# Row-table transposes moved into the histogram phase, PSUM banks reassigned in the preamble, and the dense phases cut into seven chunks

A Trainium2 kernel in raw Bass, reviewed for correctness before it was run.

## The reference

~~~python
import numpy as np
import jax
import jax.numpy as jnp
def _softmax(x, axis=-1):
    return jax.nn.softmax(x, axis=axis)
def _gelu(x):
    return jax.nn.gelu(x, approximate=True)
def _silu(x):
    return jax.nn.silu(x)
def _sigmoid(x):
    return jax.nn.sigmoid(x)
def _layernorm(x, axis=-1, eps=1e-05):
    m = jnp.mean(x, axis=axis, keepdims=True)
    v = jnp.var(x, axis=axis, keepdims=True)
    return (x - m) / jnp.sqrt(v + eps)
def _scatter_add(tgt, idx, src, axis=0):
    return tgt.at[idx].add(src)
def _segment_sum(src, seg, n):
    return jax.ops.segment_sum(src, seg, n)
kernel_name = 'mk_gnn_preln_d1_gnn_r32_bf7e59'
def setup_inputs(seed: int=0):
    np.random.seed(seed)
    _w = jnp.asarray
    def _rec_inputs():
        import jax
        import jax.numpy as jnp
        _gk = jax.random.key(seed)
        x = -0.000202 + 1 * jax.random.normal(jax.random.fold_in(_gk, 1), (3125, 128), jnp.float32)
        _s = jax.random.randint(jax.random.fold_in(_gk, 2), (50000,), 0, 3125, jnp.int32)
        _d = jax.random.randint(jax.random.fold_in(_gk, 3), (50000,), 0, 3125, jnp.int32)
        _loop = jnp.arange(3125, dtype=jnp.int32)
        src = jnp.concatenate([_s, _d, _loop])
        dst = jnp.concatenate([_d, _s, _loop])
        _o = jnp.argsort(dst, stable=True)
        src = src[_o]
        dst = dst[_o]
        return (x, src, dst)
    x, src, dst = _rec_inputs()
    def _L0_gnn_setup():
        import jax, jax.numpy as jnp
        import numpy as np
        N, E, D, H, L, FF = (50000, 15625, 128, 8, 2, 512)
        HD = D // H
        def _layernorm(x, g, b):
            mu = jnp.mean(x, axis=-1, keepdims=True)
            var = jnp.mean(jnp.square(x - mu), axis=-1, keepdims=True)
            return (x - mu) * jax.lax.rsqrt(var + 1e-05) * g + b
        def _forward(edge_index, x, Wq, bq, Wk, bk, Wv, bv, Wo, bo, Wpos, bpos, Wdeg, bdeg, ln1_g, ln1_b, ln2_g, ln2_b, W1, b1, W2, b2):
            n = x.shape[0]
            loops = jnp.arange(n, dtype=edge_index.dtype)
            src = jnp.concatenate([edge_index[0], loops])
            dst = jnp.concatenate([edge_index[1], loops])
            scale = np.float32(np.sqrt(HD))
            for l in range(L):
                xn = _layernorm(x, ln1_g[l], ln1_b[l])
                deg = jax.ops.segment_sum(jnp.ones_like(src, dtype=x.dtype), src, num_segments=n)
                deg = (deg - deg.mean()) / (jnp.std(deg, ddof=1) + 1e-06)
                pos = xn @ Wpos[l] + bpos[l] + deg[:, None] * Wdeg[l][0] + bdeg[l]
                xp = xn + pos
                q = (xp @ Wq[l] + bq[l]).reshape(n, H, HD)
                k = (xp @ Wk[l] + bk[l]).reshape(n, H, HD)
                v = (xp @ Wv[l] + bv[l]).reshape(n, H, HD)
                att = jnp.einsum('ehd,ehd->eh', q[dst], k[src]) / scale
                att = jnp.nan_to_num(jnp.clip(att, -50.0, 50.0), nan=0.0, posinf=50.0, neginf=-50.0)
                m = jax.ops.segment_max(att, dst, num_segments=n)
                ex = jnp.exp(att - m[dst])
                s = jax.ops.segment_sum(ex, dst, num_segments=n)
                alpha = ex / (s[dst] + 1e-16)
                msg = (v[src] * alpha[:, :, None]).reshape(-1, D)
                aggr = jax.ops.segment_sum(msg, dst, num_segments=n)
                x = x + (aggr @ Wo[l] + bo[l])
                h = jax.nn.gelu(_layernorm(x, ln2_g[l], ln2_b[l]) @ W1[l] + b1[l], approximate=False)
                x = x + (h @ W2[l] + b2[l])
            return x
        key = jax.random.key(seed)
        ks = jax.random.split(key, 16)
        inp = {'x': jax.random.normal(ks[0], (N, D), jnp.float32), 'edge_index': jax.random.randint(ks[1], (2, E), 0, N, jnp.int32)}
        def w(k, shape, fan_in):
            return jax.random.normal(k, shape, jnp.float32) / np.float32(np.sqrt(fan_in))
        inp['Wq'] = w(ks[2], (L, D, D), D)
        inp['Wk'] = w(ks[3], (L, D, D), D)
        inp['Wv'] = w(ks[4], (L, D, D), D)
        inp['Wo'] = w(ks[5], (L, D, D), D)
        inp['Wpos'] = w(ks[6], (L, D, D), D)
        inp['Wdeg'] = w(ks[7], (L, 1, D), 1)
        inp['W1'] = w(ks[8], (L, D, FF), D)
        inp['W2'] = w(ks[9], (L, FF, D), FF)
        for name, shape in [('bq', (L, D)), ('bk', (L, D)), ('bv', (L, D)), ('bo', (L, D)), ('bpos', (L, D)), ('bdeg', (L, D)), ('ln1_b', (L, D)), ('ln2_b', (L, D)), ('b1', (L, FF)), ('b2', (L, D))]:
            inp[name] = jnp.zeros(shape, jnp.float32)
        inp['ln1_g'] = jnp.ones((L, D), jnp.float32)
        inp['ln2_g'] = jnp.ones((L, D), jnp.float32)
        return inp
    _L0_gnn_all = _L0_gnn_setup()
    _L0_gnn_in = {k: v for k, v in _L0_gnn_all.items() if k in ('Wq', 'bq', 'Wk', 'bk', 'Wv', 'bv', 'Wo', 'bo', 'Wpos', 'bpos', 'Wdeg', 'bdeg', 'ln1_g', 'ln1_b', 'ln2_g', 'ln2_b', 'W1', 'b1', 'W2', 'b2')}
    del _L0_gnn_all
    return {'x': x, 'src': src, 'dst': dst, 'L0_gnn_Wq': _L0_gnn_in['Wq'], 'L0_gnn_bq': _L0_gnn_in['bq'], 'L0_gnn_Wk': _L0_gnn_in['Wk'], 'L0_gnn_bk': _L0_gnn_in['bk'], 'L0_gnn_Wv': _L0_gnn_in['Wv'], 'L0_gnn_bv': _L0_gnn_in['bv'], 'L0_gnn_Wo': _L0_gnn_in['Wo'], 'L0_gnn_bo': _L0_gnn_in['bo'], 'L0_gnn_Wpos': _L0_gnn_in['Wpos'], 'L0_gnn_bpos': _L0_gnn_in['bpos'], 'L0_gnn_Wdeg': _L0_gnn_in['Wdeg'], 'L0_gnn_bdeg': _L0_gnn_in['bdeg'], 'L0_gnn_ln1_g': _L0_gnn_in['ln1_g'], 'L0_gnn_ln1_b': _L0_gnn_in['ln1_b'], 'L0_gnn_ln2_g': _L0_gnn_in['ln2_g'], 'L0_gnn_ln2_b': _L0_gnn_in['ln2_b'], 'L0_gnn_W1': _L0_gnn_in['W1'], 'L0_gnn_b1': _L0_gnn_in['b1'], 'L0_gnn_W2': _L0_gnn_in['W2'], 'L0_gnn_b2': _L0_gnn_in['b2']}
def reference(x, src, dst, L0_gnn_Wq, L0_gnn_bq, L0_gnn_Wk, L0_gnn_bk, L0_gnn_Wv, L0_gnn_bv, L0_gnn_Wo, L0_gnn_bo, L0_gnn_Wpos, L0_gnn_bpos, L0_gnn_Wdeg, L0_gnn_bdeg, L0_gnn_ln1_g, L0_gnn_ln1_b, L0_gnn_ln2_g, L0_gnn_ln2_b, L0_gnn_W1, L0_gnn_b1, L0_gnn_W2, L0_gnn_b2):
    import jax
    import jax.numpy as jnp
    def _L0_gnn_ref(x, edge_index, Wq, bq, Wk, bk, Wv, bv, Wo, bo, Wpos, bpos, Wdeg, bdeg, ln1_g, ln1_b, ln2_g, ln2_b, W1, b1, W2, b2):
        import jax, jax.numpy as jnp
        import numpy as np
        N, E, D, H, L, FF = (50000, 15625, 128, 8, 2, 512)
        HD = D // H
        def _layernorm(x, g, b):
            mu = jnp.mean(x, axis=-1, keepdims=True)
            var = jnp.mean(jnp.square(x - mu), axis=-1, keepdims=True)
            return (x - mu) * jax.lax.rsqrt(var + 1e-05) * g + b
        def _forward(edge_index, x, Wq, bq, Wk, bk, Wv, bv, Wo, bo, Wpos, bpos, Wdeg, bdeg, ln1_g, ln1_b, ln2_g, ln2_b, W1, b1, W2, b2):
            n = x.shape[0]
            loops = jnp.arange(n, dtype=edge_index.dtype)
            src = jnp.concatenate([edge_index[0], loops])
            dst = jnp.concatenate([edge_index[1], loops])
            scale = np.float32(np.sqrt(HD))
            for l in range(L):
                xn = _layernorm(x, ln1_g[l], ln1_b[l])
                deg = jax.ops.segment_sum(jnp.ones_like(src, dtype=x.dtype), src, num_segments=n)
                deg = (deg - deg.mean()) / (jnp.std(deg, ddof=1) + 1e-06)
                pos = xn @ Wpos[l] + bpos[l] + deg[:, None] * Wdeg[l][0] + bdeg[l]
                xp = xn + pos
                q = (xp @ Wq[l] + bq[l]).reshape(n, H, HD)
                k = (xp @ Wk[l] + bk[l]).reshape(n, H, HD)
                v = (xp @ Wv[l] + bv[l]).reshape(n, H, HD)
                att = jnp.einsum('ehd,ehd->eh', q[dst], k[src]) / scale
                att = jnp.nan_to_num(jnp.clip(att, -50.0, 50.0), nan=0.0, posinf=50.0, neginf=-50.0)
                m = jax.ops.segment_max(att, dst, num_segments=n)
                ex = jnp.exp(att - m[dst])
                s = jax.ops.segment_sum(ex, dst, num_segments=n)
                alpha = ex / (s[dst] + 1e-16)
                msg = (v[src] * alpha[:, :, None]).reshape(-1, D)
                aggr = jax.ops.segment_sum(msg, dst, num_segments=n)
                x = x + (aggr @ Wo[l] + bo[l])
                h = jax.nn.gelu(_layernorm(x, ln2_g[l], ln2_b[l]) @ W1[l] + b1[l], approximate=False)
                x = x + (h @ W2[l] + b2[l])
            return x
        return _forward(edge_index, x, Wq, bq, Wk, bk, Wv, bv, Wo, bo, Wpos, bpos, Wdeg, bdeg, ln1_g, ln1_b, ln2_g, ln2_b, W1, b1, W2, b2)
    edge_index = jnp.stack([src, dst])
    h = jnp.maximum(_layernorm(x, axis=-1), 0.0)
    x = x + _L0_gnn_ref(h, edge_index, L0_gnn_Wq, L0_gnn_bq, L0_gnn_Wk, L0_gnn_bk, L0_gnn_Wv, L0_gnn_bv, L0_gnn_Wo, L0_gnn_bo, L0_gnn_Wpos, L0_gnn_bpos, L0_gnn_Wdeg, L0_gnn_bdeg, L0_gnn_ln1_g, L0_gnn_ln1_b, L0_gnn_ln2_g, L0_gnn_ln2_b, L0_gnn_W1, L0_gnn_b1, L0_gnn_W2, L0_gnn_b2)
    return x
_drawn_inputs = setup_inputs
def setup_inputs(seed=0):
    import zlib
    import numpy as np
    out = dict(_drawn_inputs(seed))
    spreads = {'L0_gnn_bq': (0.0, 0.1),
     'L0_gnn_bk': (0.0, 0.1),
     'L0_gnn_bv': (0.0, 0.1),
     'L0_gnn_bo': (0.0, 0.1),
     'L0_gnn_bpos': (0.0, 0.1),
     'L0_gnn_bdeg': (0.0, 0.1),
     'L0_gnn_ln1_g': (1.0, 0.2),
     'L0_gnn_ln1_b': (0.0, 0.1),
     'L0_gnn_ln2_g': (1.0, 0.2),
     'L0_gnn_ln2_b': (0.0, 0.1),
     'L0_gnn_b1': (0.0, 0.1),
     'L0_gnn_b2': (0.0, 0.1)}
    factors = {}
    for name, (base, spread) in spreads.items():
        noise = np.random.default_rng([zlib.crc32(name.encode()), seed]).standard_normal(out[name].shape)
        drawn = base * np.exp(spread * noise) if base else spread * noise
        out[name] = jnp.asarray(drawn.astype(out[name].dtype))
    for name, factor in factors.items():
        out[name] = (out[name] * factor).astype(out[name].dtype)
    return out
~~~

## The kernel before

This version passed the check below.

Parts that the change does not touch are left out, as marked.

~~~python
from contextlib import ExitStack
import numpy as np
import concourse.bass as bass
from concourse import mybir
F32 = mybir.dt.float32
BF16 = mybir.dt.bfloat16
I32 = mybir.dt.int32
U32 = mybir.dt.uint32
U8 = mybir.dt.uint8
ALU = mybir.AluOpType
ACT = mybir.ActivationFunctionType
AX = mybir.AxisListType.X
ENG = mybir.EngineType
P = 128
N, D, H, L, FF = 3125, 128, 8, 2, 512
HD = D // H
E = 103125
BLOCKS = -(-N // P)
NP = BLOCKS * P
TAIL = N - (BLOCKS - 1) * P
TILES = -(-E // P)
G = 4
RING = 4
STEPS = TILES - 1 + BLOCKS
ROUNDS = -(-STEPS // (G * RING))
GROUPS = ROUNDS * RING
STEPS_P = GROUPS * G
PADS = STEPS_P - STEPS
TILES_P = STEPS_P - (BLOCKS - 1)
SC = -(-(STEPS_P + G * RING) // P)
TC = -(-TILES_P // P)
FC = FF // P
STEP_CONSTS = 6
CONSTS = 15
KV = 2 * D
AGG = D + H
CB = 4
CHUNK_SIZES = (2, 3, 4, 4, 4, 4, 2, 2)
CHUNKS = [(sum(CHUNK_SIZES[:c]), size) for c, size in enumerate(CHUNK_SIZES)]
NCH = len(CHUNKS)
LO = 64
HI = NP // LO
POOL_ROUNDS = 3
LAG_LN2, LAG_W1, LAG_W2, LAG_LN1, LAG_QKV, LAG_Q = 1, 1, 2, 2, 3, 4
HT = 52
HSTEPS = -(-TILES // HT)
HE = HSTEPS * HT
W_POS, W_QKV, W_O, W_1, W_2 = 0, D, 4 * D, 5 * D, 5 * D + FF
W_COLS = W_2 + FC * D
V_G1, V_B1, V_G2, V_B2, V_POS, V_DEG, V_FF = range(W_COLS, W_COLS + 7)
W_ALL = V_FF + FC
R_QKV, R_O, R_2 = 0, 3 * D, 4 * D
R_ALL = 5 * D
def slots(post, pre):
    return range(0 if post is not None else LAG_LN1, NCH + (LAG_Q if pre is not None else LAG_W2))
def turn_numbers():
    numbers = {}
    for phase in range(L + 1):
        post, pre = (phase - 1 if phase else None), (phase if phase < L else None)
        for i in slots(post, pre):
            for l, which, lag in ((post, "out", 0), (post, "ln2", LAG_LN2), (pre, "ln1", LAG_LN1)):
                if l is not None and 0 <= i - lag < NCH:
                    numbers[l, which, i - lag] = len(numbers)
    return numbers
TURN = turn_numbers()
def given(g, low, high=GROUPS * L * G):
    return not isinstance(g, int) or low <= g < high
def build(nc, x_in, src_flat, src_tiles, dst_tiles, dst_last, weights, rows, wdeg_in, out):
    with ExitStack() as ctx:
        def sb(name, shape, dt=F32):
            return ctx.enter_context(nc.sbuf_tensor(name, shape, dt))
        def sem(name):
            return ctx.enter_context(nc.semaphore(name))
        bank = [ctx.enter_context(nc.psum_tensor(f"bank{i}", [P, 512], F32)) for i in range(8)]
        kv_table = [nc.dram_tensor(f"kv_table{l}", [NP, KV], F32, kind="Internal").ap() for l in range(L)]
        iota_free = sb("iota_free", [P, P])
        ones = sb("ones", [P, P])
        ident = sb("ident", [P, P])
        ident_bf = sb("ident_bf", [P, P], BF16)
        eps = sb("eps", [P, 1])
        zeros = sb("zeros", [P, BLOCKS * H])
        valid = sb("valid", [LO, HI])
        w = [sb(f"w{l}", [P, W_ALL]) for l in range(L)]
        row = [sb(f"row{l}", [P, R_ALL]) for l in range(L)]
# ... lines 85 to 91 left out
        qp = sb("qp", [P, BLOCKS, 3, D], BF16)
        qres = sb("qres", [P, 2, CB, D])
        agg = sb("agg", [P, BLOCKS, AGG])
        stats = sb("stats", [P, BLOCKS, 6])
# ... lines 96 to 99 left out
        var_eps = sb("var_eps", [P, 2, BLOCKS])
        minus_half = sb("minus_half", [P, CB])
        loop_att = sb("loop_att", [P, BLOCKS * H])
        loop_nan = sb("loop_nan", [P, BLOCKS * H], U8)
        rsum = sb("rsum", [P, BLOCKS, H])
        degrow = sb("degrow", [1, NP])
        rel = sb("rel", [P, SC * P])
        srcidx = sb("srcidx", [P, SC * P], U32)
        blockrow = sb("blockrow", [1, SC * P], I32)
        idx = sb("idx", [P, RING, G], U32)
        kvr = sb("kvr", [P, RING, G, KV])
# ... lines 111 to 123 left out
        first = sb("first", [P, BLOCKS - 1])
        stepno = sb("stepno", [P, SC])
        begun = sb("begun", [P, SC, BLOCKS - 1])
        block = sb("block", [P, SC])
        block128 = sb("block128", [P, SC])
        tileno = sb("tileno", [P, SC], U32)
        blockT = sb("blockT", [SC, P], I32)
        deg = sb("deg", [LO, HI])
        degsq = sb("degsq", [LO, HI])
        degsum = sb("degsum", [LO, 1])
        degstd = sb("degstd", [P, 1])
        degT = sb("degT", [HI, LO])
        hT = kvr[:].rearrange("p r g c -> p (r g c)").rearrange("p (u f n) -> p u f n", u=2, f=FC)
        spare = qkv[:].rearrange("p b c -> p (b c)")
# ... lines 138 to 141 left out
        spare_bf = spare_bf[:, 2 * HE:]
        digit = spare_bf[:, 0:LO * HT].rearrange("p (n t) -> p n t", t=HT)
        oh_low = spare_bf[:, LO * HT:3 * LO * HT].rearrange("p (u n t) -> p u n t", u=2, t=HT)
        oh_high = spare_bf[:, 3 * LO * HT:(3 * LO + 2 * HI) * HT].rearrange("p (u n t) -> p u n t", u=2, t=HT)
# ... lines 146 to 260 left out
        def _(sp):
# ... lines 262 to 269 left out
            sp.dma_start(blockrow[0:1, :].rearrange("a (c i) -> a c i", i=P), blockT[:].rearrange("c (a i) -> c a i", a=1)).then_inc(s_blockrow, 16)
            sp.wait_ge(s_degT, 1)
            sp.dma_start(degrow[0:1, :].rearrange("a (c i) -> a c i", i=LO), degT[:].rearrange("c (a i) -> c a i", a=1)).then_inc(s_degrow, 16)
            for l in range(L):
                table = kv_table[l].rearrange("(b p) c -> p b c", p=P)
                for c, (b0, nb) in enumerate(CHUNKS):
                    sp.wait_ge(s_qkv, l * BLOCKS + b0 + nb)
                    sp.dma_start(table[:, b0:b0 + nb, :], qkv[:, b0:b0 + nb, D:3 * D]).then_inc(s_table, 16)
            for c, (b0, nb) in enumerate(CHUNKS):
                sp.wait_ge(s_y, (L - 1) * NCH + c + 1)
                full = min(nb, N // P - b0)
                sp.dma_start(out[b0 * P:(b0 + full) * P, :].rearrange("(b p) c -> p b c", p=P), x[:, b0:b0 + full, :]).then_inc(s_out, 16)
            sp.dma_start(out[N // P * P:N, :], x[0:TAIL, N // P, :]).then_inc(s_out, 16)
            sp.wait_ge(s_out, 16 * (NCH + 1))
        @program.gpsimd
        def _(pool):
            def iota(t, pattern, base, per_partition=0):
                pool.iota(t[:], pattern, base=base, channel_multiplier=per_partition, allow_small_or_imprecise_dtypes=True).then_inc(s_const, 1)
            iota(thr, [[P, BLOCKS - 1]], P)
            iota(blockno, [[1, BLOCKS - 1]], 1)
            iota(stepno, [[P, SC]], 0, 1)
            pool.memset(ones[:], 1.0).then_inc(s_const, 1)
            pool.memset(ident[:], 0.0).then_inc(s_const, 1)
            pool.wait_ge(s_const, 5)
            pool.affine_select(out=ident[:], in_=ident[:], compare_op=ALU.not_equal, fill=1.0, base=0, pattern=[[-1, P]], channel_multiplier=1).then_inc(s_const, 1)
            for t, value in ((ident_bf, 0.0), (valid, 1.0), (eps, 1e-5), (zeros, 0.0), (minus_half, -0.5)):
                pool.memset(t[:], value).then_inc(s_const, 1)
            iota(digit, [[1, LO], [0, HT]], 0)
            iota(iota_free, [[1, P]], 0)
            pool.wait_ge(s_const, 11)
            pool.affine_select(out=ident_bf[:], in_=ident_bf[:], compare_op=ALU.not_equal, fill=1.0, base=0, pattern=[[-1, P]], channel_multiplier=1).then_inc(s_const, 1)
            pool.affine_select(out=valid[:], in_=valid[:], compare_op=ALU.is_ge, fill=0.0, base=N - 1, pattern=[[-LO, HI]], channel_multiplier=-1).then_inc(s_const, 1)
            pool.wait_ge(s_tileno, 1)
            for rows_of, tiles in ((step_dst, dst_tiles), (step_src, src_tiles)):
                for c in range(SC):
                    pool.indirect_dma_start(rows_of[:, c * P:(c + 1) * P], None, tiles, bass.IndirectOffsetOnAxis(ap=tileno[:, c:c + 1], axis=0)).then_inc(s_rows, 16)
            pool.wait_ge(s_rows, 16 * 2 * SC)
            pool.tensor_copy(step_dst_f, step_dst).then_inc(s_rows_f, 1)
            pool.tensor_copy(step_src_f, step_src).then_inc(s_rows_f, 1)
            pool.wait_ge(s_rows_f, 1)
            pool.wait_ge(s_block128, 1)
            by_step = step_dst_f.rearrange("p (c e) -> p c e", e=P)
            pool.tensor_tensor(by_step, by_step, block128[:].unsqueeze(2).broadcast_to([P, SC, P]), ALU.subtract).then_inc(s_rows_f, 1)
            def rstd_chunk(norm, c, s_var, var, s_done):
                b0, nb = CHUNKS[c]
# ... lines 315 to 333 left out
            for l in range(L):
                pool.wait_ge(s_table, 16 * NCH * (l + 1))
                with pool.Fori(0, (ROUNDS - 1) // POOL_ROUNDS) as it:
                    for u in range(POOL_ROUNDS):
                        gather_round(l, it * POOL_ROUNDS + (l * ROUNDS + u + 1))
                gather_round(l, (l + 1) * ROUNDS, pads=PADS)
                pool.wait_ge(s_xn1, (l + 1) * BLOCKS)
                pool.tensor_tensor(x[:], x[:], row[l][:, R_O:R_O + D].unsqueeze(1).broadcast_to([P, BLOCKS, D]), ALU.add).then_inc(s_bo, 1)
                for i in slots(l, l + 1 if l + 1 < L else None):
                    if 0 <= i - LAG_LN2 < NCH:
                        residual(l, i - LAG_LN2)
                    if l + 1 < L and 0 <= i - LAG_LN1 < NCH:
                        rstd_chunk(1, i - LAG_LN1, s_var1, (l + 1) * BLOCKS + blocks_by(i - LAG_LN1), s_rstd1)
                    if i < NCH:
                        rstd_chunk(2, i, s_var2, l * BLOCKS + blocks_by(i), s_rstd2)
        @program.tensor
        def _(pe):
            pe.wait_ge(s_const, STEP_CONSTS)
            pe.wait_ge(s_count, 1)
            pe.matmul(bank[0][:, 0:BLOCKS - 1], ones[:], count[:], start=True, stop=True).then_inc(s_first_ps, 1)
            pe.wait_ge(s_block, 1)
            pe.transpose(bank[1][0:SC, 0:P], block[:], ident[:]).then_inc(s_blockT_ps, 1)
            pe.wait_ge(s_const, CONSTS)
            def hist_step(k, buf, start=False, stop=False):
                pe.wait_ge(s_hist_oh, k + 1)
                for t in range(HT):
                    mm = pe.matmul(bank[2][0:LO, 0:HI], oh_low[:, buf, :, t], oh_high[:, buf, :, t], start=start and t == 0, stop=stop and t == HT - 1)
                mm.then_inc(s_hist_mm, 1)
            hist_step(0, 0, start=True)
            with pe.Fori(0, HSTEPS // 2 - 1) as i:
                hist_step(2 * i + 1, 1)
                hist_step(2 * i + 2, 0)
            for k in range(2 * (HSTEPS // 2) - 1, HSTEPS):
                hist_step(k, k % 2, stop=k == HSTEPS - 1)
            pe.wait_ge(s_deg, 1)
            pe.transpose(bank[4][0:HI, 0:LO], deg[:], ident[0:LO, 0:LO]).then_inc(s_degT_ps, 1)
            pe.wait_ge(s_degsum, 1)
            pe.matmul(bank[5][:, 0:1], ones[0:LO, :], degsum[:], start=True, stop=True).then_inc(s_degsum_ps, 1)
            def turn_rows(which, k):
                pe.wait_ge(s_rows_f, 3)
                if which:
                    pe.wait_ge(s_rowsT, k + 1)
                rows_f = (step_dst_f, step_src_f)[which]
                for c in range(k * CB, min(SC, (k + 1) * CB)):
                    mm = pe.transpose(bank[6 + k][:, c % CB * P:(c % CB + 1) * P], rows_f[:, c * P:(c + 1) * P], ident[:])
                mm.then_inc(s_rowsT_ps, 1)
            def turn(l, which, c):
                if which == "out":
                    pe.wait_ge(s_norm, l * NCH + c + 1)
                elif which == "ln1":
                    pe.wait_ge(s_xn1, l * BLOCKS + blocks_by(c))
                else:
                    pe.wait_ge(s_xn2, l * BLOCKS + blocks_by(c))
                t = TURN[l, which, c]
                if t >= 2:
                    pe.wait_ge(s_xnT, t - 1)
                b0, nb = CHUNKS[c]
                for b in range(nb):
                    mm = pe.transpose(bank[t % 2][:, b * P:(b + 1) * P], xn[:, b0 + b, :], ident[:])
                mm.then_inc(s_tp, 1)
            def pos(l, c):
                pe.wait_ge(s_xnT, TURN[l, "ln1", c] + 1)
                if l == 0 and c == 0:
                    pe.wait_ge(s_degrow, 16)
                    pe.wait_ge(s_wdeg, 1)
                banks = 2 if l == 0 else 1
                if c >= banks:
                    pe.wait_ge(s_xpT, l * NCH + c - banks + 1)
                if l >= 1 and c + LAG_LN1 - LAG_W1 < NCH:
                    pe.wait_ge(s_gelu, ((l - 1) * NCH + c + LAG_LN1 - LAG_W1 + 1) * FC - 1)
                o = pos_bank(l, c)[:, 0:CHUNKS[c][1] * P]
                pe.matmul(o, w[l][:, W_POS:W_POS + D], xnT[:, chunk_cols(c)], start=True, stop=False)
                pe.matmul(o, wdeg[0:1, l, :], degrow[0:1, chunk_cols(c)], start=False, stop=True).then_inc(s_xp_ps, 1)
            def project(l, c):
                pe.wait_ge(s_xpT, l * NCH + c + 1)
                b0, nb = CHUNKS[c]
                banks = 4 if l == 0 else 2
                for b in range(b0, b0 + nb):
                    if b >= banks:
                        pe.wait_ge(s_qkv, l * BLOCKS + b - banks + 1)
                    pe.matmul(project_bank(l, b)[:, 0:3 * D], xnT[:, b * P:(b + 1) * P], w[l][:, W_QKV:W_QKV + 3 * D], start=True, stop=True).then_inc(s_qkv_ps, 1)
            def edge_turn(l, g, r):
                n = l * GROUPS + g
                pe.wait_ge(s_oh, n + 1)
                view = onehot[:, r, :, :].bitcast(BF16).rearrange("p j (n two) -> p j n two", two=2)
                for j in range(G):
                    mm = pe.transpose(bank[r % 2][:].bitcast(BF16)[:, j * P:(j + 1) * P], view[:, j, :, 1], ident_bf[:])
                mm.then_inc(s_ohT_ps, 1)
            def edge_q(l, g, r, blocks):
                n = l * GROUPS + g
                pe.wait_ge(s_ohT, n + 1)
                for j in range(G):
                    for part in range(3):
                        mm = pe.matmul(bank[2 + r % 2][:, j * D:(j + 1) * D], onehotT[:, r % 2, j, :],
                                       qp[:, bass.ds(blocks[j], 1), part, :].rearrange("p a c -> p (a c)"), start=part == 0, stop=part == 2)
                mm.then_inc(s_qe, 1)
            def edge_sum(l, g, r):
                n = l * GROUPS + g
                pe.wait_ge(s_msg, n + 1)
                for j in range(G):
                    mm = pe.matmul(agg_bank(r, j), onehot[:, r, j, :], msg[:, r % 2, j, :], start=True, stop=True)
                mm.then_inc(s_agg_ps, 1)
            def edge_iteration(l, g, r):
                if given(g, 0, GROUPS - 1):
# ... lines 438 to 442 left out
            def attention_out(l, c):
# ... lines 444 to 447 left out
                for b in range(nb):
                    mm = pe.matmul(bank[2][:, b * D:(b + 1) * D], xnT[:, (b0 + b) * P:(b0 + b + 1) * P], w[l][:, W_O:W_O + D], start=True, stop=True)
                mm.then_inc(s_o_ps, 1)
            def hidden(l, c):
                pe.wait_ge(s_xnT, TURN[l, "ln2", c] + 1)
                for f in range(FC):
                    if c >= 1 or f >= 2:
                        pe.wait_ge(s_gelu, (l * NCH + c) * FC + f - 1)
                    if l + 1 < L and f == 0 and c + LAG_W1 - LAG_LN1 - 1 >= 0:
                        pe.wait_ge(s_xpT, (l + 1) * NCH + c + LAG_W1 - LAG_LN1)
                    pe.matmul(bank[4 + f % 2][:, 0:CHUNKS[c][1] * P], w[l][:, W_1 + f * P:W_1 + (f + 1) * P], xnT[:, chunk_cols(c)], start=True, stop=True).then_inc(s_ff1, 1)
            def ff_out(l, c):
                pe.wait_ge(s_gelu, (l * NCH + c + 1) * FC)
                if c >= 1:
                    pe.wait_ge(s_y, l * NCH + c)
                for b in range(CHUNKS[c][1]):
                    for f in range(FC):
                        mm = pe.matmul(bank[3][:, b * D:(b + 1) * D], hT[:, c % 2, f, b * P:(b + 1) * P], w[l][:, W_2 + f * D:W_2 + (f + 1) * D], start=f == 0, stop=f == FC - 1)
                mm.then_inc(s_y_ps, 1)
            def dense(post, pre):
                if post is None:
# ... lines 469 to 471 left out
                            turn(pre, "ln1", c + 1)
                        if c < NCH:
                            pos(pre, c)
                        if c >= 1:
                            project(pre, c - 1)
                    return
                for i in slots(post, pre):
                    if post is not None and i < NCH:
                        turn(post, "out", i)
                    if post is not None and 0 <= i - LAG_W2 < NCH:
                        ff_out(post, i - LAG_W2)
                    if post is not None and 0 <= i - LAG_LN2 < NCH:
                        turn(post, "ln2", i - LAG_LN2)
                    if post is not None and i < NCH:
                        attention_out(post, i)
                    if post is not None and 0 <= i - LAG_W1 < NCH:
                        hidden(post, i - LAG_W1)
                    if pre is not None and 0 <= i - LAG_LN1 < NCH:
                        turn(pre, "ln1", i - LAG_LN1)
                    if pre is not None and 0 <= i - LAG_QKV < NCH:
                        project(pre, i - LAG_QKV)
                    if pre is not None and 0 <= i - LAG_LN1 < NCH:
                        pos(pre, i - LAG_LN1)
            pe.wait_ge(s_w, 16 * (2 * L + 1))
            for which in range(2):
                for k in range(2):
                    turn_rows(which, k)
            pe.wait_ge(s_rowsT, 4)
            pe.wait_ge(s_blockrow, 16)
            dense(None, 0)
            for l in range(L):
                pe.wait_ge(s_q3, (l + 1) * NCH)
                edge_turn(l, 0, 0)
                edge_turn(l, 1, 1)
                edge_q(l, 0, 0, read_blocks(ENG.PE, 0))
                for g in range(RING):
                    edge_iteration(l, g, g)
                with pe.Fori(1, ROUNDS - 1) as it:
                    for r in range(RING):
                        edge_iteration(l, it * RING + r, r)
                for r in range(RING):
                    edge_iteration(l, GROUPS - RING + r, r)
                edge_sum(l, GROUPS - 1, RING - 1)
                dense(l, l + 1 if l + 1 < L else None)
        @program.scalar
        def _(act):
            def root_var(s_var, count):
                act.wait_ge(s_var, count)
                act.activation(std[:], mv[:, :, 1], ACT.Sqrt, bias=eps[:]).then_inc(s_std, 1)
            act.wait_ge(s_digits_i, 1)
            act.copy(low, low_i).then_inc(s_digits, 1)
            act.wait_ge(s_digits_i, 2)
            act.copy(high, high_i).then_inc(s_digits, 1)
            act.wait_ge(s_const, CONSTS)
            act.wait_ge(s_x, 16)
            for b in range(BLOCKS):
                act.activation(x[:, b, :], x0[:, b, :], ACT.Identity, accum_out=x_sums[:, 0, b:b + 1]).then_inc(s_sums_in, 1)
            act.wait_ge(s_mean_in, 1)
            for b in range(BLOCKS):
                act.activation(x[:, b, :], x0[:, b, :], ACT.Square, bias=shift[:, b:b + 1], accum_out=x_sums[:, 1, b:b + 1]).then_inc(s_sums_in, 1)
            root_var(s_var_in, 1)
            act.wait_ge(s_shift, 1)
            for b in range(BLOCKS):
                act.activation(x[:, b, :], x0[:, b, :], ACT.Relu, bias=shift[:, b:b + 1], scale=rstd[:, b:b + 1], accum_out=x_sums[:, 0, b:b + 1]).then_inc(s_relu, 1)
            act.wait_ge(s_relu, BLOCKS)
            for b in range(BLOCKS):
                act.activation(xn[:, b, :], x[:, b, :], ACT.Square, accum_out=x_sums[:, 1, b:b + 1]).then_inc(s_squares, 1)
            root_var(s_var1, BLOCKS)
            act.wait_ge(s_shift, 2)
            for b in range(BLOCKS):
                act.activation(xn[:, b, :], x[:, b, :], ACT.Identity, bias=shift[:, b:b + 1], scale=rstd[:, b:b + 1]).then_inc(s_xn1, 1)
            act.wait_ge(s_degsum_ps, 1)
            act.activation(degstd[:], bank[5][:, 0:1], ACT.Sqrt, scale=1.0 / (N - 1)).then_inc(s_degstd, 1)
            for which, table in enumerate((rel, srcidx)):
                for k in range(2):
                    act.wait_ge(s_rowsT_ps, 2 * which + k + 1)
                    cols = slice(k * CB * P, min(SC, (k + 1) * CB) * P)
                    act.copy(table[:, cols], bank[6 + k][:, 0:cols.stop - cols.start]).then_inc(s_rowsT, 1)
            act.wait_ge(s_rowsT, 4)
            act.copy(rel[:, STEPS_P:STEPS_P + G * RING], rel[:, 0:G * RING]).then_inc(s_rowsT, 1)
            act.copy(srcidx[:, STEPS_P:STEPS_P + G * RING], srcidx[:, 0:G * RING]).then_inc(s_rowsT, 1)
            def untranspose(l, which, c, gain=None, shift=None):
                t = TURN[l, which, c]
                act.wait_ge(s_tp, t + 1)
                source = bank[t % 2][:, 0:CHUNKS[c][1] * P]
                if gain is None:
                    act.copy(xnT[:, chunk_cols(c)], source).then_inc(s_xnT, 1)
                else:
                    act.activation(xnT[:, chunk_cols(c)], source, ACT.Identity, bias=w[l][:, shift:shift + 1], scale=w[l][:, gain:gain + 1]).then_inc(s_xnT, 1)
            def q_first(l, c):
                act.wait_ge(s_qkv, l * BLOCKS + CHUNKS[c][0] + CHUNKS[c][1])
                act.copy(chunk_blocks(qp[:, :, 0, :], c), chunk_blocks(qkv[:, :, 0:D], c)).then_inc(s_q1, 1)
            def q_second(l, c):
                act.wait_ge(s_r1, l * NCH + c + 1)
                act.copy(chunk_blocks(qp[:, :, 1, :], c), qres[:, c % 2, 0:CHUNKS[c][1], :]).then_inc(s_q2, 1)
            def edge_copy(l, g, r):
                n = l * GROUPS + g
                act.wait_ge(s_ohT_ps, n + 1)
                act.copy(onehotT[:, r % 2, :, :].rearrange("p j e -> p (j e)"), bank[r % 2][:].bitcast(BF16)[:, 0:G * P]).then_inc(s_ohT, 1)
            def edge_exp(l, g, r):
                n = l * GROUPS + g
                act.wait_ge(s_attc, n + 1)
                act.activation(msg[:, r % 2, :, D:AGG], attc[:, r % 2, :].rearrange("p (j h) -> p j h", h=H), ACT.Exp).then_inc(s_ex, 1)
            def edge_iteration(l, g, r):
                edge_exp(l, g, r)
                if given(g, 0, GROUPS - 2):
                    edge_copy(l, g + 2, (r + 2) % RING)
            def gelu(l, c):
                for f in range(FC):
# ... lines 581 to 583 left out
                    n = CHUNKS[c][1] * P
                    act.activation(hT[:, c % 2, f, 0:n], bank[4 + f % 2][:, 0:n], ACT.Gelu, bias=w[l][:, V_FF + f:V_FF + f + 1]).then_inc(s_gelu, 1)
            def dense(post, pre):
                if post is None:
# ... lines 588 to 609 left out
            for l in range(L):
# ... lines 611 to 614 left out
                for g in range(RING):
                    edge_iteration(l, g, g)
                with act.Fori(1, ROUNDS - 1) as it:
                    for r in range(RING):
                        edge_iteration(l, it * RING + r, r)
# ... lines 620 to 623 left out
        def _(dve):
# ... lines 625 to 634 left out
            dve.wait_ge(s_first_ps, 1)
            link(dve.tensor_tensor(first[:], bank[0][:, 0:BLOCKS - 1], blockno[:], ALU.add))
            link(dve.tensor_tensor(begun[:], first[:].unsqueeze(1).broadcast_to([P, SC, BLOCKS - 1]), stepno[:].unsqueeze(2).broadcast_to([P, SC, BLOCKS - 1]), ALU.is_le))
            dve.tensor_reduce(block[:], begun[:], AX, ALU.add).then_inc(s_block, 1)
            dve.wait_ge(s_block, 1)
            link(dve.tensor_tensor(stepno[:], stepno[:], block[:], ALU.subtract))
            dve.tensor_scalar(tileno[:], stepno[:], float(TILES_P - 1), None, ALU.min).then_inc(s_tileno, 1)
            dve.tensor_scalar(block128[:], block[:], float(P), None, ALU.mult).then_inc(s_block128, 1)
            dve.wait_ge(s_blockT_ps, 1)
            dve.tensor_copy(blockT[:], bank[1][0:SC, 0:P]).then_inc(s_blockT, 1)
            dve.wait_ge(s_src, 16)
            dve.tensor_scalar(low_i, src_nat, LO - 1, None, ALU.bitwise_and).then_inc(s_digits_i, 1)
            dve.tensor_scalar(high_i, src_nat, LO.bit_length() - 1, None, ALU.logical_shift_right).then_inc(s_digits_i, 1)
            stats_done = [0]
            def norm_stats(c, source, s_var):
# ... lines 650 to 661 left out
            def scale_and_shift(n):
# ... lines 663 to 665 left out
                dve.scalar_tensor_tensor(out=shift[:], in0=mv[:, :, 0], scalar=-1.0, in1=rstd[:], op0=ALU.mult, op1=ALU.mult).then_inc(s_shift, 1)
            def hist_step(k, buf, t0):
                if k >= 2:
                    dve.wait_ge(s_hist_mm, k - 1)
                for oh, values, size in ((oh_low, low, LO), (oh_high, high, HI)):
                    ins = dve.tensor_tensor(oh[:, buf, :, :], digit[:, 0:size, :], values[:, bass.ds(t0, HT)].unsqueeze(1).broadcast_to([P, size, HT]), ALU.is_equal)
                ins.then_inc(s_hist_oh, 1)
            def input_mean():
                dve.wait_ge(s_sums_in, BLOCKS)
                dve.tensor_scalar(shift[:], x_sums[:, 0, :], -1.0 / D, None, ALU.mult).then_inc(s_mean_in, 1)
                dve.tensor_scalar(mv[:, :, 0], x_sums[:, 0, :], 1.0 / D, None, ALU.mult)
            def input_var():
                dve.wait_ge(s_sums_in, 2 * BLOCKS)
                dve.tensor_scalar(mv[:, :, 1], x_sums[:, 1, :], 1.0 / D, None, ALU.mult).then_inc(s_var_in, 1)
            def first_layer_var():
                dve.wait_ge(s_squares, BLOCKS)
                link(dve.tensor_scalar(x_sums[:], x_sums[:], 1.0 / D, None, ALU.mult))
                link(dve.tensor_tensor(shift[:], x_sums[:, 0, :], x_sums[:, 0, :], ALU.mult))
                dve.tensor_copy(mv[:, :, 0], x_sums[:, 0, :])
                dve.tensor_tensor(mv[:, :, 1], x_sums[:, 1, :], shift[:], ALU.subtract).then_inc(s_var1, BLOCKS)
            dve.wait_ge(s_const, CONSTS)
            dve.wait_ge(s_digits, 2)
            for k in range(HSTEPS):
                hist_step(k, k % 2, k * HT)
                if k == 2:
                    input_mean()
                elif k == 6:
                    input_var()
                elif k == 7:
                    scale_and_shift(0)
                elif k == HSTEPS - 3:
                    first_layer_var()
                elif k == HSTEPS - 2:
                    scale_and_shift(1)
            dve.wait_ge(s_hist_mm, HSTEPS)
            dve.scalar_tensor_tensor(out=deg[:], in0=bank[2][0:LO, 0:HI], scalar=1.0 - (E + N) / N, in1=valid[:], op0=ALU.add, op1=ALU.mult).then_inc(s_deg, 1)
            dve.wait_ge(s_deg, 1)
            link(dve.tensor_tensor(degsq[:], deg[:], deg[:], ALU.mult))
            dve.tensor_reduce(degsum[:], degsq[:], AX, ALU.add).then_inc(s_degsum, 1)
            dve.wait_ge(s_degT_ps, 1)
            dve.tensor_copy(degT[:], bank[4][0:HI, 0:LO]).then_inc(s_degT, 1)
            dve.wait_ge(s_w, 16 * (2 * L + 1))
            dve.wait_ge(s_degstd, 1)
            link(dve.tensor_scalar(degstd[:], degstd[:], 1e-6, None, ALU.add))
            link(dve.reciprocal(degstd[:], degstd[:]))
            dve.tensor_scalar(wdeg[:], wdeg[:], degstd[0:1, :], None, ALU.mult).then_inc(s_wdeg, 1)
            for l in range(L):
                link(dve.tensor_tensor(pos_bias[:, l:l + 1], w[l][:, V_POS:V_POS + 1], w[l][:, V_DEG:V_DEG + 1], ALU.add))
                link(dve.tensor_scalar(w[l][:, W_QKV:W_QKV + D], w[l][:, W_QKV:W_QKV + D], HD ** -0.5, None, ALU.mult))
                link(dve.tensor_scalar(row[l][:, R_QKV:R_QKV + D], row[l][:, R_QKV:R_QKV + D], HD ** -0.5, None, ALU.mult))
            def position(l, c):
                dve.wait_ge(s_xp_ps, l * NCH + c + 1)
                cols = chunk_cols(c)
                dve.scalar_tensor_tensor(out=xnT[:, cols], in0=pos_bank(l, c)[:, 0:CHUNKS[c][1] * P], scalar=pos_bias[:, l:l + 1],
                                         in1=xnT[:, cols], op0=ALU.add, op1=ALU.add).then_inc(s_xpT, 1)
            def qkv_bias(l, c):
                b0, nb = CHUNKS[c]
                for b in range(b0, b0 + nb):
                    dve.wait_ge(s_qkv_ps, l * BLOCKS + b + 1)
                    dve.tensor_tensor(qkv[:, b, :], project_bank(l, b)[:, 0:3 * D], row[l][:, R_QKV:R_QKV + 3 * D], ALU.add).then_inc(s_qkv, 1)
            def q_rest(l, c):
                dve.wait_ge(s_q1, l * NCH + c + 1)
                if l or c >= 2:
                    dve.wait_ge(s_q3, l * NCH + c - 1)
                dve.tensor_tensor(qres[:, c % 2, 0:CHUNKS[c][1], :], chunk_blocks(qkv[:, :, 0:D], c), chunk_blocks(qp[:, :, 0, :], c), ALU.subtract).then_inc(s_r1, 1)
# ... lines 731 to 735 left out
            def self_loops(l):
# ... lines 737 to 739 left out
                link(dve.tensor_tensor(loop_nan[:], loop_att[:], loop_att[:], ALU.not_equal))
                link(dve.tensor_scalar(loop_att[:], loop_att[:], -50.0, 50.0, ALU.max, ALU.min))
                dve.copy_predicated(loop_att[:], loop_nan[:], zeros[:]).then_inc(s_loop_att, 1)
                dve.wait_ge(s_loop_ex, l + 1)
# ... lines 744 to 746 left out
            def attention_norm(l, c):
# ... lines 748 to 750 left out
                dve.tensor_tensor(by_head(chunk_blocks(xn, c)), by_head(chunk_blocks(agg[:, :, 0:D], c)),
                                  rsum[:, b0:b0 + nb, :].unsqueeze(3).broadcast_to([P, nb, H, HD]), ALU.mult).then_inc(s_norm, 1)
            def add_to_x(l, c, which, s_product, s_done):
                dve.wait_ge(s_product, l * NCH + c + 1)
                dve.tensor_tensor(chunk_blocks(x, c), chunk_blocks(x, c), chunk_bank(which, c), ALU.add).then_inc(s_done, 1)
            def dense(post, pre):
                if post is not None:
# ... lines 758 to 788 left out
            def edge_onehot(l, g, r):
                dve.tensor_tensor(onehot[:, r, :, :], iota_free[:].unsqueeze(1).broadcast_to([P, G, P]),
                                  rel[:, bass.ds(g * G, G)].unsqueeze(2).broadcast_to([P, G, P]), ALU.is_equal).then_inc(s_oh, 1)
            def edge_stage(g, r):
                dve.tensor_copy(idx[:, r, :], srcidx[:, bass.ds(g * G, G)]).then_inc(s_idx[r], 1)
            def edge_prod(l, g, r, kv_round):
                n = l * GROUPS + g
# ... lines 796 to 799 left out
                dve.wait_ge(s_qe, n + 1)
                dve.tensor_tensor(prod[:], kvr[:, r, :, 0:D], bank[2 + r % 2][:].rearrange("p (j c) -> p j c", c=D), ALU.mult).then_inc(s_prod, 1)
            def edge_att(l, g, r):
                n = l * GROUPS + g
                dve.wait_ge(s_prod, n + 1)
                dve.tensor_reduce(att[:, r % 2, :], prod[:].rearrange("p j (h d) -> p (j h) d", d=HD), AX, ALU.add).then_inc(s_att, 1)
            def edge_clip(l, g, r):
                n = l * GROUPS + g
                dve.wait_ge(s_att, n + 1)
                dve.tensor_tensor(attnan[:, r % 2, :], att[:, r % 2, :], att[:, r % 2, :], ALU.not_equal)
                dve.tensor_scalar(attc[:, r % 2, :], att[:, r % 2, :], -50.0, 50.0, ALU.max, ALU.min).then_inc(s_clip, 1)
            def edge_guard(l, g, r):
                dve.copy_predicated(attc[:, r % 2, :], attnan[:, r % 2, :], zeros[:, 0:G * H]).then_inc(s_attc, 1)
# ... lines 813 to 820 left out
            def edge_iteration(l, g, r, kv_round):
# ... lines 822 to 848 left out
                edge_guard(l, g, r)
            dve.wait_ge(s_rowsT, 6)
            for r in range(RING):
                edge_stage(r, r)
# ... lines 853 to 855 left out
            for l in range(L):
# ... lines 857 to 873 left out
                edge_stage(GROUPS - 1 + RING, RING - 1)
                dve.wait_ge(s_agg, (l + 1) * STEPS_P)
                dense(l, l + 1 if l + 1 < L else None)
OUT_SHAPE = (N, D)
def kernel(**inputs):
# ... lines 879 to 901 left out
    args = {k: nc.dram_tensor(k, a.shape, mybir.dt.from_np(a.dtype), kind="ExternalInput").ap() for k, a in arrays.items()}
    out = nc.dram_tensor("out", OUT_SHAPE, F32, kind="ExternalOutput").ap()
# ... lines 904 to 907 left out
~~~

## The change

The change shortens the preamble and the dense phases. The transposes that build `rel` and `srcidx` now run on the tensor engine in the middle of the degree histogram. Each of the four gets its own bank, so they no longer wait for ScalarE between them, while the degree transpose and degree sum move to banks 2 and 3. `input_var`, `first_layer_var` and both `scale_and_shift` calls on VectorE each move one histogram step earlier, and the node blocks are regrouped from eight chunks to seven.

~~~diff
--- before.py
+++ after.py
@@ -34,9 +34,9 @@
 CONSTS = 15
 KV = 2 * D
 AGG = D + H
 CB = 4
-CHUNK_SIZES = (2, 3, 4, 4, 4, 4, 2, 2)
+CHUNK_SIZES = (2, 4, 4, 4, 4, 4, 3)
 CHUNKS = [(sum(CHUNK_SIZES[:c]), size) for c, size in enumerate(CHUNK_SIZES)]
 NCH = len(CHUNKS)
 LO = 64
 HI = NP // LO
@@ -358,26 +358,30 @@
                 pe.wait_ge(s_hist_oh, k + 1)
                 for t in range(HT):
                     mm = pe.matmul(bank[2][0:LO, 0:HI], oh_low[:, buf, :, t], oh_high[:, buf, :, t], start=start and t == 0, stop=stop and t == HT - 1)
                 mm.then_inc(s_hist_mm, 1)
+            def turn_rows(which, k):
+                rows_f = (step_dst_f, step_src_f)[which]
+                for c in range(k * CB, min(SC, (k + 1) * CB)):
+                    mm = pe.transpose(bank[4 + 2 * which + k][:, c % CB * P:(c % CB + 1) * P], rows_f[:, c * P:(c + 1) * P], ident[:])
+                mm.then_inc(s_rowsT_ps, 1)
+            def hist_pairs(low_pair, high_pair):
+                with pe.Fori(low_pair, high_pair) as i:
+                    hist_step(2 * i + 1, 1)
+                    hist_step(2 * i + 2, 0)
             hist_step(0, 0, start=True)
-            with pe.Fori(0, HSTEPS // 2 - 1) as i:
-                hist_step(2 * i + 1, 1)
-                hist_step(2 * i + 2, 0)
+            hist_pairs(0, HSTEPS // 2 - 3)
+            pe.wait_ge(s_rows_f, 3)
+            for which in range(2):
+                for k in range(2):
+                    turn_rows(which, k)
+            hist_pairs(HSTEPS // 2 - 3, HSTEPS // 2 - 1)
             for k in range(2 * (HSTEPS // 2) - 1, HSTEPS):
                 hist_step(k, k % 2, stop=k == HSTEPS - 1)
             pe.wait_ge(s_deg, 1)
-            pe.transpose(bank[4][0:HI, 0:LO], deg[:], ident[0:LO, 0:LO]).then_inc(s_degT_ps, 1)
+            pe.transpose(bank[2][0:HI, 0:LO], deg[:], ident[0:LO, 0:LO]).then_inc(s_degT_ps, 1)
             pe.wait_ge(s_degsum, 1)
-            pe.matmul(bank[5][:, 0:1], ones[0:LO, :], degsum[:], start=True, stop=True).then_inc(s_degsum_ps, 1)
-            def turn_rows(which, k):
-                pe.wait_ge(s_rows_f, 3)
-                if which:
-                    pe.wait_ge(s_rowsT, k + 1)
-                rows_f = (step_dst_f, step_src_f)[which]
-                for c in range(k * CB, min(SC, (k + 1) * CB)):
-                    mm = pe.transpose(bank[6 + k][:, c % CB * P:(c % CB + 1) * P], rows_f[:, c * P:(c + 1) * P], ident[:])
-                mm.then_inc(s_rowsT_ps, 1)
+            pe.matmul(bank[3][:, 0:1], ones[0:LO, :], degsum[:], start=True, stop=True).then_inc(s_degsum_ps, 1)
             def turn(l, which, c):
                 if which == "out":
                     pe.wait_ge(s_norm, l * NCH + c + 1)
                 elif which == "ln1":
@@ -492,11 +496,8 @@
                         project(pre, i - LAG_QKV)
                     if pre is not None and 0 <= i - LAG_LN1 < NCH:
                         pos(pre, i - LAG_LN1)
             pe.wait_ge(s_w, 16 * (2 * L + 1))
-            for which in range(2):
-                for k in range(2):
-                    turn_rows(which, k)
             pe.wait_ge(s_rowsT, 4)
             pe.wait_ge(s_blockrow, 16)
             dense(None, 0)
             for l in range(L):
@@ -536,21 +537,21 @@
             act.wait_ge(s_relu, BLOCKS)
             for b in range(BLOCKS):
                 act.activation(xn[:, b, :], x[:, b, :], ACT.Square, accum_out=x_sums[:, 1, b:b + 1]).then_inc(s_squares, 1)
             root_var(s_var1, BLOCKS)
+            for which, table in enumerate((rel, srcidx)):
+                for k in range(2):
+                    act.wait_ge(s_rowsT_ps, 2 * which + k + 1)
+                    cols = slice(k * CB * P, min(SC, (k + 1) * CB) * P)
+                    act.copy(table[:, cols], bank[4 + 2 * which + k][:, 0:cols.stop - cols.start]).then_inc(s_rowsT, 1)
+            act.wait_ge(s_rowsT, 4)
+            act.copy(rel[:, STEPS_P:STEPS_P + G * RING], rel[:, 0:G * RING]).then_inc(s_rowsT, 1)
+            act.copy(srcidx[:, STEPS_P:STEPS_P + G * RING], srcidx[:, 0:G * RING]).then_inc(s_rowsT, 1)
             act.wait_ge(s_shift, 2)
             for b in range(BLOCKS):
                 act.activation(xn[:, b, :], x[:, b, :], ACT.Identity, bias=shift[:, b:b + 1], scale=rstd[:, b:b + 1]).then_inc(s_xn1, 1)
             act.wait_ge(s_degsum_ps, 1)
-            act.activation(degstd[:], bank[5][:, 0:1], ACT.Sqrt, scale=1.0 / (N - 1)).then_inc(s_degstd, 1)
-            for which, table in enumerate((rel, srcidx)):
-                for k in range(2):
-                    act.wait_ge(s_rowsT_ps, 2 * which + k + 1)
-                    cols = slice(k * CB * P, min(SC, (k + 1) * CB) * P)
-                    act.copy(table[:, cols], bank[6 + k][:, 0:cols.stop - cols.start]).then_inc(s_rowsT, 1)
-            act.wait_ge(s_rowsT, 4)
-            act.copy(rel[:, STEPS_P:STEPS_P + G * RING], rel[:, 0:G * RING]).then_inc(s_rowsT, 1)
-            act.copy(srcidx[:, STEPS_P:STEPS_P + G * RING], srcidx[:, 0:G * RING]).then_inc(s_rowsT, 1)
+            act.activation(degstd[:], bank[3][:, 0:1], ACT.Sqrt, scale=1.0 / (N - 1)).then_inc(s_degstd, 1)
             def untranspose(l, which, c, gain=None, shift=None):
                 t = TURN[l, which, c]
                 act.wait_ge(s_tp, t + 1)
                 source = bank[t % 2][:, 0:CHUNKS[c][1] * P]
@@ -688,23 +689,23 @@
             for k in range(HSTEPS):
                 hist_step(k, k % 2, k * HT)
                 if k == 2:
                     input_mean()
+                elif k == 5:
+                    input_var()
                 elif k == 6:
-                    input_var()
-                elif k == 7:
                     scale_and_shift(0)
+                elif k == HSTEPS - 4:
+                    first_layer_var()
                 elif k == HSTEPS - 3:
-                    first_layer_var()
-                elif k == HSTEPS - 2:
                     scale_and_shift(1)
             dve.wait_ge(s_hist_mm, HSTEPS)
             dve.scalar_tensor_tensor(out=deg[:], in0=bank[2][0:LO, 0:HI], scalar=1.0 - (E + N) / N, in1=valid[:], op0=ALU.add, op1=ALU.mult).then_inc(s_deg, 1)
             dve.wait_ge(s_deg, 1)
             link(dve.tensor_tensor(degsq[:], deg[:], deg[:], ALU.mult))
             dve.tensor_reduce(degsum[:], degsq[:], AX, ALU.add).then_inc(s_degsum, 1)
             dve.wait_ge(s_degT_ps, 1)
-            dve.tensor_copy(degT[:], bank[4][0:HI, 0:LO]).then_inc(s_degT, 1)
+            dve.tensor_copy(degT[:], bank[2][0:HI, 0:LO]).then_inc(s_degT, 1)
             dve.wait_ge(s_w, 16 * (2 * L + 1))
             dve.wait_ge(s_degstd, 1)
             link(dve.tensor_scalar(degstd[:], degstd[:], 1e-6, None, ALU.add))
             link(dve.reciprocal(degstd[:], degstd[:]))
~~~

## The check

The check is the build for the chip, then a run in the instruction-level simulator with its race detector on. The run must end, and the outputs must be finite and agree with the reference within bounds. The ways it can end:

A. it passes
B. a data race: two accesses to the same memory (SBUF, PSUM or DRAM) that nothing orders, a PSUM bank conflict among them
C. a semaphore race: a wait that different increments can meet, or an increment or clear that is not ordered with a wait and can change what the wait sees
D. deadlock or hang: instructions wait on each other for ever, whether the build finds the cycle, the simulator stops, or the run times out
E. NaN or inf turns up in an output or on the way
F. wrong values: finite, but they differ from the reference by more than the check allows
G. a read of memory that was never written or still holds another tile's data, or an access out of bounds
H. the build refuses the kernel: no space, an operand or instruction that the hardware rules do not allow, or a check of the builder such as low-precision accumulation
I. the chip stops the program with an error

## The review, before the run

**Histogram split.** `HSTEPS` is 16.
- PE runs step 0, then `hist_pairs(0, 5)` for steps 1 to 10, the row transposes, `hist_pairs(5, 7)` for steps 11 to 14, and step 15 with `stop`. Every step runs once, and the buffers still alternate.
- The bank 2 group stays open across the transposes, which write banks 4 to 7. The Trainium skill's PSUM page says a first matmul clears written-bits only in its own bank, so the partial counts survive.

**Deadlock.**
- After step 10 PE waits on `s_rows_f` 3. GpSimd produces that from its own constants, `s_tileno`, the row DMAs and `s_block128`. VectorE issues its part before the histogram, so nothing in the chain needs a later histogram step.
- VectorE at k=12 needs `s_hist_mm` 11, which steps 0 to 10 supply. It then runs `first_layer_var`, which needs only ScalarE's squares.
- ScalarE finishes `root_var(s_var1, BLOCKS)` before it waits on `s_rowsT_ps`. So `scale_and_shift(1)` at k=13 gets its standard deviation whether or not the row copies are done.
- Earlier hooks: `input_var` at k=5 needs `s_mean_in` from k=2, and `scale_and_shift(0)` at k=6 needs the variance from k=5. Both are in order.

**Banks 4 to 7.** `bank[4 + 2 * which + k]` gives four distinct banks, each written once and read once. ScalarE waits for `2 * which + k + 1` before each copy. Dropping the old `s_rowsT` wait is safe because no bank is reused. PE still has `pe.wait_ge(s_rowsT, 4)` before `dense(None, 0)`, so later writes follow all four reads. VectorE still waits for 6, and ScalarE makes 4 + 2 increments.

**Bank 2.** VectorE reads the counts and raises `s_deg`, and PE waits for it before the degree transpose. VectorE copies `degT` after `s_degT_ps`. The first `pos` waits for `s_degrow`, which follows `s_degT` through SP.

**Bank 3.** `degsum` is its first use. ScalarE reads it and raises `s_degstd`, VectorE then raises `s_wdeg`, and the first `pos` waits for that. Until then `turn` writes only banks 0 and 1. Both reads are therefore ordered before either bank is reused, whichever banks `pos_bank` and `project_bank` name.

**Chunks.** 2+4+4+4+4+4+3 = 25 blocks. The maximum of 4 fits `qres`, `minus_half`, a 512-column bank and `hT`. The last chunk starts at block 22, so `full` = min(3, 24−22) = 2 and the tail DMA covers block 24. `s_out` gets 7+1 increments of 16, which matches `NCH + 1`. `s_table` is 16·7 per layer on both sides.

**Odd chunk count.** This is the place that deserves the least trust.
- `qres` is indexed by `c % 2`. At l=1, c=0, `dve.wait_ge(s_q3, l * NCH + c - 1)` asks for 6, which leaves out layer 0's chunk 6, the last user of slot 0. With eight chunks the count was exact.
- The edge phase closes the gap. PE waits `s_q3` ≥ 7 before it, and VectorE waits on `s_qe` from that PE work before layer 1's dense phase, so every layer 0 use is ordered earlier.
- `hT` aliases `kvr` and is separated by the same phase.
- The first "out" turn is now number 7, in bank 1. The last edge copy out of bank 1 completed before `edge_q` passed its `s_ohT` wait.

**Lags.** The shared bank of `hidden` and `pos` uses waits written in `NCH` and the lags. For `pos` chunk c they require GELU through f=2 of chunk c+1, and they still agree with seven chunks.

**Row sources.** `step_dst_f` and `step_src_f` are read earlier than before, after `s_rows_f` 3. `rel` and `srcidx` are written earlier, but their first readers on VectorE, `edge_onehot` and `edge_stage`, come much later. The replicated tail, columns 832 to 847, is still ordered by `act.wait_ge(s_rowsT, 4)`.

**Numerics.** No arithmetic or dtype changes. The residual risk is a chunk assumption in the omitted helper lines.

Chances: A 90%, B 4%, C 1%, D 2%, E 0.5%, F 1%, G 0.5%, H 0.5%, I 0.5%.

Forecast: A

## The result

The version passed the check.

## Which parts matter

Each of these was run through the same check:

- the change without its part at lines 369 to 498 (from `pe.transpose(bank[4][0:HI, 0:LO], deg[:], ident[0:LO, 0:LO]).then_inc(`) of the kernel before: failed with a data race ("PsumBankConflict: PSUM bank conflict (core 0): PE WRITE(bank4) and the earlier Activation READ(bank4) both use PSUM bank 4, partitions 0-31, and nothing orders them: the earlier instruction is Activation instruction #105 and engine PE is only synchronized with Activation instructions through #104. Two engines may not access one 2048-byte PSUM bank within the same 32-partition quadrant at the same time, reads included and whether or not their bytes overlap (here partitions 0-127 on Activation and 0-49 on PE): the bank is one single-ported RAM per partitio")
- the change without its part at lines 540 to 540 (from `act.wait_ge(s_shift, 2)`) of the kernel before: deadlocked ("DeadlockException: Deadlock detected! / simulate(): machine quiescent with 29 timeline(s) still parked — deadlock: /   core 0 I-1152: parked on SemWait { wait: SyncWait { sync_type: semaphore, id: 117, ant_name: Some("s_rowsT"), wait_mode: sem_ge_imm, wait_value: Some(4), wait_reg: None }, receive_overhead_ns: 12 }")
- the change without its part at lines 544 to 552 (from `act.activation(degstd[:], bank[5][:, 0:1], ACT.Sqrt, scale=1.0 / (N - `) of the kernel before: failed with a data race ("RaceCondition: Single-core race (core 0) / WRITE(rel) without proper synchronization with prior op READ(rel) which is Activation instruction #109, but this WRITE is only synchronized with Activation instructions through #108. / Prior Instruction I-4704 : ACT TensorCopy wait:S[s_rowsT]>=4 out=[dt.float32@rel_set+832:[[896, 128], [1, 16]]] in=[dt.float32@rel_set:[[896, 128], [1, 16]]]  update:S[s_rowsT]++1")

## Why

**Banks 4 to 7.** The four row transposes go to `bank[4 + 2 * which + k]`, so each of the four has its own bank. ScalarE reads each after its own `act.wait_ge(s_rowsT_ps, 2 * which + k + 1)`. Before `dense(None, 0)`, PE keeps `pe.wait_ge(s_rowsT, 4)`. Four copies give four increments, so PE writes none of these banks again until all four are read.

**Degree transpose and degree sum.** These follow the row transposes on PE and come before that wait, so with the waits as printed they must stay out of banks 4 to 7.
- The run without the part at lines 369 to 498 kept the degree transpose in bank 4. It failed on a PE write against the read by Activation instruction #105, with PE synchronised only through #104.
- The printed ScalarE code gives 2 digit copies, 25 Identity, 25 Square, one Sqrt, 25 Relu, 25 Square and one Sqrt, which is 104. So #105 is the first `rel` copy, out of bank 4. The 0-49 partitions on the PE side are `HI` = 50.
- In bank 2, the write follows VectorE's read of the counts, because VectorE raises `s_deg` and PE waits `pe.wait_ge(s_deg, 1)`. In the printed code, bank 3 is first used by the degree sum. ScalarE's Sqrt reads it after `s_degsum_ps`. The chain `s_degstd`, `s_wdeg` then precedes the first `pos`.

**The row copies on ScalarE.** They must appear exactly once.
- Without the part at line 540 they are absent. PE's `pe.wait_ge(s_rowsT, 4)` comes before `dense(None, 0)` in PE's code. Its producer should stand on ScalarE between `root_var(s_var1, BLOCKS)` and `act.wait_ge(s_shift, 2)`, and there it is missing. The deadlock is a missing producer, not a cycle.
- Without the part at lines 544 to 552 the copies appear twice. By the same count #105 to #108 are the four copies and #109 is the `rel` tail copy, which matches the tool's `rel_set+832`. `act.wait_ge(s_rowsT, 4)` covers only the first four, so a second write of `rel` is unordered with #109's read, on the same engine. That run also left the Sqrt reading bank 5; what this does to the values was not reported.

**The open histogram group.** `HSTEPS` = 16: step 0, steps 1 to 10, the transposes, steps 11 to 14, then step 15 with `stop`. The group in bank 2 stays open across the transposes. A first write clears written-bits only in its own bank (the Trainium skill's PSUM page), and the transposes are in banks 4 to 7. Putting one in bank 2 would have clobbered the group (not run).

**The mid-histogram wait.** PE waits `pe.wait_ge(s_rows_f, 3)` after step 10. GpSimd's side needs `s_tileno` and `s_block128`, which VectorE raises before its histogram loop. ScalarE's `root_var(s_var1, BLOCKS)` comes before its wait on `s_rowsT_ps`, so VectorE's `scale_and_shift(1)` does not depend on the row copies. The passing run shows no cycle.

**Seven chunks.** The sizes sum to 25, and the last chunk starts at block 22, so `full` is 2. The odd count loosens one printed wait. At l=1, c=0, `dve.wait_ge(s_q3, l * NCH + c - 1)` asks for 6 and leaves out layer 0's chunk 6, which shares slot 0. PE's `pe.wait_ge(s_q3, (l + 1) * NCH)`, which is 7, stands before the edge phase. VectorE's `s_qe` waits in that phase carry the order on.

**Not settled.** No run isolates the chunk sizes, the histogram split, the earlier VectorE hooks or the place of the copies relative to `act.wait_ge(s_shift, 2)`. No timing is shown.

## On a chip

The pass rests on the simulator's ordering and bank rules; no run on a chip is shown. The Trainium skill's PSUM page says the chip neither arbitrates nor stalls a bank collision, and that its written-bits belong to physical banks, so the histogram group held open across the transposes leans on that page's measurements.

## The review in hindsight

The review forecast a pass and was right. The step that decided it was following each reassigned bank to its next writer. It found "four distinct banks, each written once and read once", then tied the later writes to `pe.wait_ge(s_rowsT, 4)`, and tied banks 2 and 3 to `s_deg` and the `s_degstd`, `s_wdeg` chain.

The run that left the degree transpose in bank 4 confirms that this was a sensitive point, because PE is not ordered after the first ScalarE copy there. The review said the new banks were safe but did not say that the old ones would now fail. The order of PE's code, with the degree transpose before `pe.wait_ge(s_rowsT, 4)`, would have shown it.

It also checked the 4 + 2 increments of `s_rowsT` against the waits for 4 and 6. The deadlock run shows that the four copies are what release PE.

It named the odd chunk count as the place of least trust and worked out that the `s_q3` wait no longer covers the last user of the slot. It closed that with the edge phase. The pass agrees, though no run isolates it.

## What to carry to other kernels

When a PSUM read-back moves earlier or loses its wait, list every later writer of those banks, and every later reader on another engine, up to the first wait that covers that read, and move or order each one: here a degree transpose left in bank 4 conflicted, although PE was already synchronised with ScalarE through the instruction just before the read. When a block of copies moves between places in an engine's stream, check that it exists exactly once, since none left PE waiting for ever and two raced on `rel`. A semaphore count covers only the increments it reaches: a wait for 4 did not cover the fifth copy, even on the engine that issued it.
